# Perceiver block kernel: expert-weight loads cut into eight paced pieces, and the key-buffer fill moved behind the first layer norm

A Trainium2 kernel in raw Bass, reviewed for correctness before it was run.

## The reference

~~~python
import numpy as np
import jax
import jax.numpy as jnp
def _softmax(x, axis=-1):
    return jax.nn.softmax(x, axis=axis)
def _gelu(x):
    return jax.nn.gelu(x, approximate=True)
def _silu(x):
    return jax.nn.silu(x)
def _sigmoid(x):
    return jax.nn.sigmoid(x)
def _layernorm(x, axis=-1, eps=1e-05):
    m = jnp.mean(x, axis=axis, keepdims=True)
    v = jnp.var(x, axis=axis, keepdims=True)
    return (x - m) / jnp.sqrt(v + eps)
def _scatter_add(tgt, idx, src, axis=0):
    return tgt.at[idx].add(src)
def _segment_sum(src, seg, n):
    return jax.ops.segment_sum(src, seg, n)
kernel_name = 'mk_perceiver_d1_seqx_r8_b17c1d'
def setup_inputs(seed: int=0):
    np.random.seed(seed)
    _w = jnp.asarray
    def _rec_inputs():
        import jax
        import jax.numpy as jnp
        _rk = jax.random.key(seed)
        x = 7.22e-05 + 1 * jax.random.normal(jax.random.fold_in(_rk, 1), (2, 128, 128), jnp.float32)
        _lenS = 128 - jax.random.randint(jax.random.fold_in(_rk, 7), (2,), 0, max(1, 128 // 4) + 1, jnp.int32)
        _lenS2 = 2048 - jax.random.randint(jax.random.fold_in(_rk, 8), (2,), 0, max(1, 2048 // 4) + 1, jnp.int32)
        _ctx_1024P = jax.random.normal(jax.random.fold_in(_rk, 11), (2, 16, 128), jnp.float32)
        _ctx_1024c = jax.random.dirichlet(jax.random.fold_in(_rk, 511), 0.3 * jnp.ones((16,), jnp.float32), (2, 2048))
        _ctx_1024t = jnp.einsum('bsk,bkd->bsd', _ctx_1024c, _ctx_1024P)
        _ctx_1024t = _ctx_1024t * jax.lax.rsqrt(jnp.mean(jnp.square(_ctx_1024t)) + 1e-12) * 0.953939
        ctx_1024 = 4.13588e-05 + 0.999923 * (_ctx_1024t + 0.3 * jax.random.normal(jax.random.fold_in(_rk, 611), (2, 2048, 128), jnp.float32))
        return (x, ctx_1024)
    x, ctx_1024 = _rec_inputs()
    def _L0_xattn_setup():
        import jax, jax.numpy as jnp
        import numpy as np
        D_MODEL = 128
        NUM_HEADS = 16
        D_K = D_MODEL // NUM_HEADS
        CLAMP = 1000000000.0
        EPS = 1e-12
        def _split_heads(x):
            b, s, _ = x.shape
            return x.reshape(b, s, NUM_HEADS, D_K).transpose(0, 2, 1, 3)
        key = jax.random.key(seed)
        ks = jax.random.split(key, 11)
        B, S, D = (4, 256, D_MODEL)
        std = 1.0 / np.sqrt(D)
        inp = {'Q': jax.random.normal(ks[0], (B, S, D), jnp.float32), 'K': jax.random.normal(ks[1], (B, S, D), jnp.float32), 'V': jax.random.normal(ks[2], (B, S, D), jnp.float32), 'Wq': jax.random.normal(ks[3], (D, D), jnp.float32) * std, 'bq': jnp.zeros((D,), jnp.float32), 'Wk': jax.random.normal(ks[4], (D, D), jnp.float32) * std, 'bk': jnp.zeros((D,), jnp.float32), 'Wv': jax.random.normal(ks[5], (D, D), jnp.float32) * std, 'bv': jnp.zeros((D,), jnp.float32), 'Wo': jax.random.normal(ks[6], (D, D), jnp.float32) * std, 'bo': jnp.zeros((D,), jnp.float32)}
        return inp
    _L0_xattn_all = _L0_xattn_setup()
    _L0_xattn_in = {k: v for k, v in _L0_xattn_all.items() if k in ('Wq', 'bq', 'Wk', 'bk', 'Wv', 'bv', 'Wo', 'bo')}
    del _L0_xattn_all
    def _L0_attn_setup():
        import jax, jax.numpy as jnp
        import numpy as np
        import math
        DIM = 128
        NUM_HEADS = 16
        HEAD_DIM = DIM // NUM_HEADS
        MAX_BIAS = 8.0
        SCALE = HEAD_DIM ** (-0.5)
        def _alibi_slopes(n):
            def pow2(n):
                start = 2.0 ** (-2.0 ** (-(math.log2(n) - 3)))
                return [start * start ** i for i in range(n)]
            if math.log2(n).is_integer():
                return pow2(n)
            c = 2 ** math.floor(math.log2(n))
            return pow2(c) + _alibi_slopes(2 * c)[0::2][:n - c]
        def _rotate_half(t):
            t1, t2 = jnp.split(t, 2, axis=-1)
            return jnp.concatenate([-t2, t1], axis=-1)
        key = jax.random.key(seed)
        k1, k2, k3, k4 = jax.random.split(key, 4)
        B, N, C = (2, 256, DIM)
        x = jax.random.normal(k1, (B, N, C), dtype=jnp.float32)
        qkv_w = jax.random.normal(k2, (3 * C, C), dtype=jnp.float32) * C ** (-0.5)
        proj_w = jax.random.normal(k3, (C, C), dtype=jnp.float32) * C ** (-0.5)
        proj_b = jax.random.normal(k4, (C,), dtype=jnp.float32) * 0.01
        slopes = jnp.asarray(np.array(_alibi_slopes(NUM_HEADS), dtype=np.float32))
        return {'x': x, 'qkv_w': qkv_w, 'proj_w': proj_w, 'proj_b': proj_b, 'slopes': slopes}
    _L0_attn_all = _L0_attn_setup()
    _L0_attn_in = {k: v for k, v in _L0_attn_all.items() if k in ('qkv_w', 'proj_w', 'proj_b', 'slopes')}
    del _L0_attn_all
    def _L0_ffn_setup():
        import jax, jax.numpy as jnp
        import numpy as np
        B, L, D = (4, 64, 128)
        E, TOP_K = (16, 4)
        F = 4 * D
        key = jax.random.key(seed)
        ks = jax.random.split(key, 6)
        scale = 0.02
        return {'x': jax.random.normal(ks[0], (B, L, D), jnp.float32), 'keys': jax.random.normal(ks[1], (E, D), jnp.float32), 'w1': jax.random.normal(ks[2], (E, F, D), jnp.float32) * scale, 'b1': jnp.zeros((E, F), jnp.float32), 'w2': jax.random.normal(ks[3], (E, D, F), jnp.float32) * scale, 'b2': jnp.zeros((E, D), jnp.float32), 'rw': jax.random.normal(ks[4], (E, D), jnp.float32) * scale, 'rb': jnp.zeros((E,), jnp.float32)}
    _L0_ffn_all = _L0_ffn_setup()
    _L0_ffn_in = {k: v for k, v in _L0_ffn_all.items() if k in ('keys', 'w1', 'b1', 'w2', 'b2', 'rw', 'rb')}
    del _L0_ffn_all
    return {'x': x, 'ctx_1024': ctx_1024, 'L0_xattn_Wq': _L0_xattn_in['Wq'], 'L0_xattn_bq': _L0_xattn_in['bq'], 'L0_xattn_Wk': _L0_xattn_in['Wk'], 'L0_xattn_bk': _L0_xattn_in['bk'], 'L0_xattn_Wv': _L0_xattn_in['Wv'], 'L0_xattn_bv': _L0_xattn_in['bv'], 'L0_xattn_Wo': _L0_xattn_in['Wo'], 'L0_xattn_bo': _L0_xattn_in['bo'], 'L0_attn_qkv_w': _L0_attn_in['qkv_w'], 'L0_attn_proj_w': _L0_attn_in['proj_w'], 'L0_attn_proj_b': _L0_attn_in['proj_b'], 'L0_attn_slopes': _L0_attn_in['slopes'], 'L0_ffn_keys': _L0_ffn_in['keys'], 'L0_ffn_w1': _L0_ffn_in['w1'], 'L0_ffn_b1': _L0_ffn_in['b1'], 'L0_ffn_w2': _L0_ffn_in['w2'], 'L0_ffn_b2': _L0_ffn_in['b2'], 'L0_ffn_rw': _L0_ffn_in['rw'], 'L0_ffn_rb': _L0_ffn_in['rb']}
def reference(x, ctx_1024, L0_xattn_Wq, L0_xattn_bq, L0_xattn_Wk, L0_xattn_bk, L0_xattn_Wv, L0_xattn_bv, L0_xattn_Wo, L0_xattn_bo, L0_attn_qkv_w, L0_attn_proj_w, L0_attn_proj_b, L0_attn_slopes, L0_ffn_keys, L0_ffn_w1, L0_ffn_b1, L0_ffn_w2, L0_ffn_b2, L0_ffn_rw, L0_ffn_rb):
    import jax
    import jax.numpy as jnp
    def _L0_xattn_ref(Q, K, V, Wq, bq, Wk, bk, Wv, bv, Wo, bo):
        import jax, jax.numpy as jnp
        import numpy as np
        D_MODEL = 128
        NUM_HEADS = 16
        D_K = D_MODEL // NUM_HEADS
        CLAMP = 1000000000.0
        EPS = 1e-12
        def _split_heads(x):
            b, s, _ = x.shape
            return x.reshape(b, s, NUM_HEADS, D_K).transpose(0, 2, 1, 3)
        Qh = _split_heads(Q @ Wq.T + bq)
        Kh = _split_heads(K @ Wk.T + bk)
        Vh = _split_heads(V @ Wv.T + bv)
        scale = jnp.sqrt(jnp.asarray(D_K, Qh.dtype))
        scores = jnp.einsum('bhqd,bhkd->bhqk', Qh, Kh) / scale
        scores = scores - jnp.max(scores, axis=-1, keepdims=True)
        scores = jnp.clip(scores, -CLAMP, CLAMP)
        attn = jax.nn.softmax(scores, axis=-1)
        attn = jnp.clip(attn, EPS, None)
        attn = attn / jnp.sum(attn, axis=-1, keepdims=True)
        ctx = jnp.einsum('bhqk,bhkd->bhqd', attn, Vh)
        b, h, s, dk = ctx.shape
        ctx = ctx.transpose(0, 2, 1, 3).reshape(b, s, D_MODEL)
        return ctx @ Wo.T + bo
    def _L0_attn_ref(x, qkv_w, proj_w, proj_b, slopes):
        import jax, jax.numpy as jnp
        import numpy as np
        import math
        DIM = 128
        NUM_HEADS = 16
        HEAD_DIM = DIM // NUM_HEADS
        MAX_BIAS = 8.0
        SCALE = HEAD_DIM ** (-0.5)
        def _alibi_slopes(n):
            def pow2(n):
                start = 2.0 ** (-2.0 ** (-(math.log2(n) - 3)))
                return [start * start ** i for i in range(n)]
            if math.log2(n).is_integer():
                return pow2(n)
            c = 2 ** math.floor(math.log2(n))
            return pow2(c) + _alibi_slopes(2 * c)[0::2][:n - c]
        def _rotate_half(t):
            t1, t2 = jnp.split(t, 2, axis=-1)
            return jnp.concatenate([-t2, t1], axis=-1)
        B, N, C = x.shape
        H, D = (NUM_HEADS, HEAD_DIM)
        qkv = (x @ qkv_w.T).reshape(B, N, 3, H, D).transpose(2, 0, 3, 1, 4)
        q, k, v = (qkv[0], qkv[1], qkv[2])
        inv_freq = 1.0 / 10000.0 ** (jnp.arange(0, D, 2, dtype=jnp.float32) / D)
        freqs = jnp.arange(N, dtype=jnp.float32)[:, None] * inv_freq[None, :]
        sin = jnp.tile(jnp.sin(freqs), (1, 2))
        cos = jnp.tile(jnp.cos(freqs), (1, 2))
        q = q * cos + _rotate_half(q) * sin
        k = k * cos + _rotate_half(k) * sin
        attn = jnp.einsum('bhqd,bhkd->bhqk', q, k) * SCALE
        pos = jnp.arange(N, dtype=jnp.float32)
        diff = pos[None, :] - pos[:, None]
        diff = jnp.where(diff > 0, 0.0, diff)
        alibi = diff[None, :, :] * slopes[:, None, None] * MAX_BIAS
        attn = attn + alibi[None]
        w = jax.nn.softmax(attn, axis=-1)
        out = jnp.einsum('bhqk,bhkd->bhqd', w, v)
        out = out.transpose(0, 2, 1, 3).reshape(B, N, C)
        return out @ proj_w.T + proj_b
    def _L0_ffn_ref(x, keys, w1, b1, w2, b2, rw, rb):
        import jax, jax.numpy as jnp
        import numpy as np
        B, L, D = (4, 64, 128)
        E, TOP_K = (16, 4)
        F = 4 * D
        diff = x[:, :, None, :] - keys
        dist2 = jnp.sum(diff * diff, axis=-1)
        logits = -dist2 + jnp.einsum('bld,ed->ble', x, rw) + rb
        topv, topi = jax.lax.top_k(logits, TOP_K)
        w = jax.nn.softmax(topv, axis=-1)
        hidden = jax.nn.gelu(jnp.einsum('bld,efd->blef', x, w1) + b1, approximate=False)
        exp_out = jnp.einsum('blef,edf->bled', hidden, w2) + b2
        sel = jnp.take_along_axis(exp_out, topi[..., None], axis=2)
        fused = jnp.sum(w[..., None] * sel, axis=2)
        return fused
    x = x + _L0_xattn_ref(_layernorm(x, axis=-1), ctx_1024, ctx_1024, L0_xattn_Wq, L0_xattn_bq, L0_xattn_Wk, L0_xattn_bk, L0_xattn_Wv, L0_xattn_bv, L0_xattn_Wo, L0_xattn_bo)
    x = x + _L0_attn_ref(_layernorm(x, axis=-1), L0_attn_qkv_w, L0_attn_proj_w, L0_attn_proj_b, L0_attn_slopes)
    x = x + _L0_ffn_ref(_layernorm(x, axis=-1), L0_ffn_keys, L0_ffn_w1, L0_ffn_b1, L0_ffn_w2, L0_ffn_b2, L0_ffn_rw, L0_ffn_rb)
    return x
_drawn_inputs = setup_inputs
def setup_inputs(seed=0):
    import zlib
    import numpy as np
    out = dict(_drawn_inputs(seed))
    spreads = {'L0_xattn_bq': (0.0, 0.294),
     'L0_xattn_bk': (0.0, 2.0),
     'L0_xattn_bv': (0.0, 0.1),
     'L0_xattn_bo': (0.0, 0.1),
     'L0_ffn_b1': (0.0, 0.43),
     'L0_ffn_b2': (0.0, 0.1),
     'L0_ffn_rb': (0.0, 2.0)}
    factors = {'L0_attn_proj_b': 6.533, 'L0_ffn_rw': 8.0}
    for name, (base, spread) in spreads.items():
        noise = np.random.default_rng([zlib.crc32(name.encode()), seed]).standard_normal(out[name].shape)
        drawn = base * np.exp(spread * noise) if base else spread * noise
        out[name] = jnp.asarray(drawn.astype(out[name].dtype))
    for name, factor in factors.items():
        out[name] = (out[name] * factor).astype(out[name].dtype)
    return out
~~~

## The kernel before

This version passed the check below.

Parts that the change does not touch are left out, as marked.

~~~python
import numpy as np
import concourse.bass as bass
from concourse import mybir
from contextlib import ExitStack
B, S, D, H = 2, 128, 128, 16
DK = D // H
CTX = 2048
E, F, TOP = 16, 512, 4
FC = F // 128
NK = CTX // 128
PAIRS = H // 2
GH = 4
NG = H // GH
HALF = 64
M_ROWS = 3
TERM0 = 16
TERMS = [(0, 0), (0, 1), (0, 2), (1, 0), (1, 1), (2, 0)]
STACKS = [(0, 0, 2), (0, 2, PAIRS), (1, 0, PAIRS)]
K_RUNS = [(0, 3), (3, 2), (5, 1)]
SCALE = DK ** -0.5
LN_EPS = 1e-5
CLIP = 1e-12
MAX_BIAS = 8.0
MINUS_ONES2 = 0xBF80BF80 - (1 << 32)
def build(nc, x, ctxT, wq, wk, wv, wo, bqk, bv, bo, qkvw, projw, projb, slopes,
          keysT, w1, b1, w2, b2, rwT, rb, ident_in, blocks_in, rot_in, dist_in, tri_in, quart_in, sumrow_in, sel3_in, out):
    fp32, bf16, i32 = mybir.dt.float32, mybir.dt.bfloat16, mybir.dt.int32
    ALU, ACT, AX = mybir.AluOpType, mybir.ActivationFunctionType, mybir.AxisListType
    with ExitStack() as es:
        def sb(name, shape, dt=fp32):
            return es.enter_context(nc.sbuf_tensor(name, shape, dt))
        def sem(name):
            return es.enter_context(nc.semaphore(name))
# ... lines 34 to 48 left out
        bvB, boB, pbB, slB = (sb(n, [128, w]) for n, w in (("bvB", D), ("boB", D), ("pbB", D), ("slB", H)))
        w1s = sb("w1s", [128, E * F])
        b1s = sb("b1s", [128, E * FC])
        b2s = sb("b2s", [E, D])
        keys_s, rw_s = sb("keys_s", [128, E]), sb("rw_s", [128, E])
# ... lines 54 to 61 left out
        qr = sb("qr", [128, B * S])
        qp = sb("qp", [128, len(TERMS), B * S], bf16)
        NE = 4
        ex = sb("ex", [128, NE, 512])
        mx2 = sb("mx2", [128, B, H, 4])
        mx = sb("mx", [128, B, H])
        mxr = sb("mxr", [128, GH])
        mpad = sb("mpad", [128, 2, GH // 2, 128], bf16)
        oS = sb("oS", [128, B, 512])
        zero = sb("zero", [128, 8])
        expo = sb("expo", [128, 64])
        st = sb("st", [128, B, 6])
        mv = sb("mv", [128, B, 2])
        rstd = sb("rstd", [128, B])
        xn = sb("xn", [128, B, D])
        xT = sb("xT", [128, B * S])
        rec = sb("rec", [128, B, H])
        cn = sb("cn", [128, B, D])
        cnT = sb("cnT", [128, B * S])
        qsq = sb("qsq", [128, B * S])
        blbk = sb("blbk", [128, H])
        kmaxc = sb("kmaxc", [B * H, 1])
        kbc = sb("kbc", [B * H, 128])
        count = sb("count", [128, B])
        fk = sb("fk", [128, 2, 128], bf16)
        fq = sb("fq", [128, 2, 2, 128], bf16)
        fv = sb("fv", [128, GH, DK + 1])
        fo = sb("fo", [128, 128])
        facc = sb("facc", [128, 128])
        sm = sb("sm", [128, B, H])
        sl8 = sb("sl8", [128, H])
        qT = sb("qT", [128, B, 128])
        kq = sb("kq", [128, B, GH, 128])
        rope0 = sb("rope0", [128, 3, 2 * D])
        neg = sb("neg", [128, 128])
        gk = sb("gk", [128, E])
        ksq2 = sb("ksq2", [128, E])
        lg = sb("lg", [128, B, E])
        lmx = sb("lmx", [128, B])
        x2s = sb("x2s", [128, B])
        rk = sb("rk", [128, B, E])
        wr = sb("wr", [128, B, E])
        wsum = sb("wsum", [128, B])
        wT = sb("wT", [E, B * S])
        sel3 = sb("sel3", [3 * E, E])
        sel3b = sb("sel3b", [3 * E, E], bf16)
        wr3 = sb("wr3", [128, B, 3, E], bf16)
        wrr = sb("wrr", [128, B, E])
        w3T = sb("w3T", [3 * E, B * S], bf16)
        nrm = sb("nrm", [128, B, H])
        qbk = sb("qbk", [128, B, H])
        sumq = sb("sumq", [128, B, H])
        low = sb("low", [128, B, H])
        onec = sb("onec", [128, 128])
        flag = sb("flag", [1, B], i32)
        parts_d = nc.dram_tensor("parts_d", [B, 2, 3, DK * PAIRS, CTX], bf16).ap()
        qparts_d = nc.dram_tensor("qparts_d", [2, len(TERMS), DK * PAIRS, B * S], bf16).ap()
        kflat = kst[:].rearrange("p b r k -> p (b r k)").bitcast(fp32)
        w2s = kflat[:, 0:E * FC * D].rearrange("p (n d) -> p n d", d=D)
        sc = [v.rearrange("p (h k) -> p h k", h=H) for v in (cT[:, 1, :], kflat[:, 12288:14336])]
        pT = [cT[:, b, :].rearrange("p (h k) -> p h k", h=H) for b in range(B)]
        cflat = cT[:].rearrange("p b k -> p (b k)")
        rope = [rope0[:], kflat[:, 8192:8192 + 6 * D].rearrange("p (t n) -> p t n", t=3)]
        rankw = [kflat[:, 10240 + 512 * n:10752 + 512 * n].rearrange("p (b e f) -> p b e f", b=B, e=E) for n in range(2)]
        yT = kflat[:, 12288:12544]
        fe, fC = kr[:, 0, 0:512], kr[:, 0, 512:1024]
        kp = w1s[:, 0:6144].bitcast(bf16).rearrange("p (n t k) -> p n t k", n=2 * B, t=3)
        ksq = ex[:].rearrange("p n k -> p (n k)").bitcast(bf16).rearrange("p (n k) -> p n k", n=2 * NG)
        hid = [cflat[:, 1024 * i:1024 * (i + 1)].rearrange("p (f t) -> p f t", f=FC) for i in range(4)]
        ps = es.enter_context(nc.psum_tensor("ps", [128, 8, 512], fp32))
        d_x, d_w, d_wq, d_wv, d_q, d_wt, d_w2, d_out, d_const, d_bl, d_bv = (sem("d_" + n) for n in (
            "x", "w", "wq", "wv", "q", "wt", "w2", "out", "const", "bl", "bv"))
        d_c0 = sem("d_c00")
        d_c = [sem(f"d_c{n}") for n in range(2 * B)]
        d_kb = [sem(f"d_kb{n}") for n in range(len(STACKS))]
        d_kd = [sem(f"d_kd{n}") for n in range(2 * B)]
        d_qd = sem("d_qd")
        d_fg, d_fc, d_fs = ([sem(f"d_{n}{b}") for b in range(B)] for n in ("fg", "fc", "fs"))
        f_C, f_Cc, f_sc, f_ex, f_max, f_pv, f_add, f_end, f_clr = ([sem(f"s_f_{n}{b}") for b in range(B)] for n in (
            "C", "Cc", "sc", "ex", "max", "pv", "add", "end", "clr"))
        s = {n: sem("s_" + n) for n in (
            "dve", "pool", "init", "rstd", "xn", "xT", "xTc", "q", "qf", "qparts", "kproj", "k0", "kr", "kparts",
            "ksq", "kn", "kmx", "v", "vau", "unitA", "redA", "mpad", "mT", "mrow", "scB", "exp", "pv", "blk", "kmxT",
            "ones", "v2", "zb", "va", "selb", "nrm", "lowa", "okc", "tab", "qkv", "rope", "qkT", "qkTc", "s2", "sc2",
            "ex2", "pT", "pTd", "pTa", "pv2", "lgt", "rex", "wts", "wTp", "wTc", "up", "gelu", "wb", "mul", "down",
            "yc", "yt", "oS", "oT", "bnd", "bndq", "cnt", "flag", "cn", "cnT", "cnTc", "o", "x1")}
        block = es.enter_context(nc.Block())
        def ring_jobs():
            out = []
            for u in range(8 * B * NG):
                out.append(("unit", u))
                if u % 8 == 0 and u:
                    out.append(("turn", u // 8 - 1))
            out.append(("turn", B * NG - 1))
            return out
        JOBS = ring_jobs()
        SLOT = {job: i % 2 for i, job in enumerate(JOBS)}
        BEFORE = {job: JOBS[i - 2] for i, job in enumerate(JOBS) if i >= 2}
        N_UNITS = 8 * B * NG
        TILES = B * NG * NK // 2
        def unit_of(u):
            g = u // 8
            return g // NG, 2 * (g % NG) + (u % 8) // 4, u % 4
        N_CONST = 17
        LEAD = 2
        AHEAD = 4
        TAIL = [2, 7]
        kst_v = kst[:].rearrange("p b r k -> p (b r) k")
        vau_v = vau[:].rearrange("p c h d -> p (c h) d")
        oS_v = oS[:].rearrange("p b n -> p (b n)")
        CHECK = TILES - 8 - LEAD
        def bad_rows(eng, b):
            eng.wait_ge(s["flag"], b + 1)
            return eng.value_load(flag[0:1, b:b + 1], min_val=0, max_val=128)
        def clip_moves(sp, b):
            with sp.If(bad_rows(sp, b)):
                with sp.Fori(0, NG) as n:
                    for r in range(2):
                        sp.dma_start(fq[:, r], qst[:, bass.ds(2 * n + r, 1), :, b * S:(b + 1) * S]
                                     .rearrange("p r a n -> p (r a) n")).then_inc(d_fg[b], 16)
                    sp.dma_start(fo[:], oS[:, b, bass.ds(128 * n, 128)]).then_inc(d_fg[b], 16)
                    with sp.Fori(0, NK) as c:
                        it = n * NK + c
                        sp.wait_ge(f_pv[b], it + 1)
                        sp.dma_start(fk[:], kst[:, b, bass.ds(2 * n, 2), bass.ds(128 * c, 128)]).then_inc(d_fc[b], 16)
                        sp.dma_start(fv[:], vau_v[:, bass.ds(c * H + n * GH + b * NK * H, GH), :]).then_inc(d_fc[b], 16)
                    sp.wait_ge(f_add[b], (n + 1) * NK)
                    sp.dma_start(oS[:, b, bass.ds(128 * n, 128)], facc[:]).then_inc(d_fs[b], 16)
                sp.wait_ge(d_fs[b], NG * 16)
                sp.wait_ge(f_end[b], 1)
        @block.sync
        def _(sp):
            sp.dma_start(wks[:], wk).then_inc(d_w, 16)
            sp.dma_start(cT[:, 0, 0:512], ctxT[0, :, 0:512]).then_inc(d_c0, 16)
            sp.dma_start(cT[:, 0, 512:1024], ctxT[0, :, 512:1024]).then_inc(d_c[0], 16)
            sp.dma_start(xs[:], x.rearrange("b s d -> s b d")).then_inc(d_x, 16)
            sp.dma_start(cols[:, 0:2], bqk).then_inc(d_w, 16)
            sp.dma_start(ident[:], ident_in).then_inc(d_x, 16)
            sp.dma_start(wqs[:], wq).then_inc(d_wq, 16)
            sp.dma_start(cT[:, 0, 1024:CTX], ctxT[0, :, 1024:CTX]).then_inc(d_c[1], 16)
            sp.dma_start(cT[:, 1, 0:1024], ctxT[1, :, 0:1024]).then_inc(d_c[2], 16)
            sp.dma_start(wvs[:], wv).then_inc(d_wv, 16)
            sp.dma_start(cT[:, 1, 1024:CTX], ctxT[1, :, 1024:CTX]).then_inc(d_c[3], 16)
            def parts_out(n):
                b, k0 = n // 2, 1024 * (n % 2)
                sp.wait_ge(s["kparts"], n + 1)
                for a in range(2):
                    sp.dma_start(parts_d[b, a, :, :, k0:k0 + 1024].rearrange("t r n -> r t n"), kp[HALF * a:HALF * a + HALF, n])\
                        .then_inc(d_kd[n], 16)
            def stack(i, parities=(0, 1)):
                b, p0, p1 = STACKS[i]
                sp.wait_ge(s["ones"], 2 * (b + 1))
                sp.wait_ge(d_kd[2 * b], 32)
                sp.wait_ge(d_kd[2 * b + 1], 32)
                for a in parities:
                    for t0, m in K_RUNS:
                        r0 = HALF * a + TERM0 + DK * t0
                        src = parts_d[b, a, 0:m].rearrange("t (d p) n -> (t d) p n", d=DK)
                        sp.dma_start(kst[r0:r0 + DK * m, b, p0:p1, :], src[:, p0:p1, :]).then_inc(d_kb[i], 16)
            parts_out(0)
            parts_out(1)
            sp.wait_ge(s["qparts"], 1)
            for a in range(2):
                sp.dma_start(qparts_d[a].rearrange("t r n -> r t n"), qp[HALF * a:HALF * a + HALF]).then_inc(d_qd, 16)
            stack(0, [0])
            sp.wait_ge(s["init"], 1)
            sp.wait_ge(d_qd, 32)
            for a in range(2):
                r0 = HALF * a + TERM0
                sp.dma_start(qst[r0:HALF * a + HALF, :, a, :],
                             qparts_d[a].rearrange("t (d p) n -> (t d) p n", d=DK)).then_inc(d_q, 16)
            stack(0, [1])
            stack(1)
            parts_out(2)
            parts_out(3)
            stack(2)
            for n in range(2 * B):
                sp.wait_ge(d_kd[n], 32)
            for n in range(4):
                sp.dma_start(w1s[:, n * E * F // 4:(n + 1) * E * F // 4], w1[:, n * E * F // 4:(n + 1) * E * F // 4])\
                    .then_inc(d_wt, 16)
            clip_moves(sp, 0)
            sp.wait_ge(s["scB"], NG * NK)
            for n in range(4):
                sp.dma_start(w2s[:, 16 * n:16 * n + 16, :], w2[:, 16 * n:16 * n + 16, :]).then_inc(d_w2, 16)
            clip_moves(sp, 1)
            sp.wait_ge(s["x1"], 1)
            sp.dma_start(out.rearrange("b s d -> s b d"), xs[:]).then_inc(d_out, 16)
            sp.wait_ge(d_out, 16)
        @block.gpsimd
        def _(pool):
            chain = [0]
            def link(ins):
                chain[0] += 1
                ins.then_inc(s["pool"], 1)
                pool.wait_ge(s["pool"], chain[0])
            def rstds(n, b0=0, b1=B):
                pool.wait_ge(s["rstd"], 2 * n + 1)
                pool.tensor_tensor(rstd[:, b0:b1], rstd[:, b0:b1], expo[:, b0:b1], ALU.pow).then_inc(s["rstd"], 1)
            pool.dma_start(blocks[:], blocks_in).then_inc(d_bl, 16)
            pool.dma_start(bvB[:], bv.broadcast_to([128, D])).then_inc(d_bv, 16)
            def ones(n):
                pool.memset(kst[:, n // 2, :, 1024 * (n % 2):1024 * (n % 2) + 1024].bitcast(i32), MINUS_ONES2).then_inc(s["ones"], 1)
            link(pool.memset(expo[:, 0:B], -0.5))
            link(pool.memset(expo[:, 32:64], 0.5))
            ones(0)
            rstds(0)
            for n in range(1, 2 * B):
                ones(n)
            link(pool.memset(onec[:], 1.0))
            link(pool.memset(mpad[:].bitcast(i32), 0))
            link(pool.memset(vau[:, :, :, DK:DK + 1], 1.0))
            pool.sem_inc(s["init"], 1)
            for n in range(B * NK // 4):
                if n == 0:
                    pool.wait_ge(d_bv, 16)
                pool.wait_ge(s["va"], n + 1)
                v4 = vau[:, 4 * n:4 * n + 4, :, 0:DK]
                pool.tensor_tensor(v4, v4, bvB[:].rearrange("p (h d) -> p h d", h=H).unsqueeze(1).broadcast_to([128, 4, H, DK]),
                                   ALU.add).then_inc(s["vau"], 1)
            pool.wait_ge(s["nrm"], 1)
            n32 = nrm[:].rearrange("p b h -> p (b h)")
            pool.tensor_tensor(n32, n32, expo[:, 32:64], ALU.pow).then_inc(s["nrm"], 1)
            for dst, src in ((wos[:], wo), (boB[:], bo.broadcast_to([128, D])), (qkvs[:], qkvw), (projs[:], projw),
                             (pbB[:], projb.broadcast_to([128, D])), (slB[:], slopes.broadcast_to([128, H])),
                             (rot[:], rot_in), (dist[:], dist_in), (tri[:], tri_in), (quart[:], quart_in), (sumrow[:], sumrow_in),
                             (b1s[:], b1), (b2s[:], b2), (keys_s[:], keysT), (rw_s[:], rwT), (rb_s[:], rb), (sel3[:], sel3_in)):
                pool.dma_start(dst, src).then_inc(d_const, 16)
            pool.wait_ge(d_const, 16 * N_CONST)
            link(pool.tensor_scalar(sl8[:], slB[:], MAX_BIAS, None, ALU.mult))
            link(pool.tensor_tensor(alibi[:], dist[:].unsqueeze(1).broadcast_to([128, H, 128]),
                                    sl8[:].unsqueeze(2).broadcast_to([128, H, 128]), ALU.mult))
            link(pool.memset(neg[:], -1.0))
            link(pool.tensor_scalar(gk[:], keys_s[:], 2.0, None, ALU.mult))
            link(pool.tensor_tensor(gk[:], gk[:], rw_s[:], ALU.add))
            link(pool.tensor_tensor(ksq2[:], keys_s[:], keys_s[:], ALU.mult))
            link(pool.tensor_tensor(xs[:], xs[:], boB[:].unsqueeze(1).broadcast_to([128, B, D]), ALU.add))
            pool.sem_inc(s["tab"], 1)
            rstds(1, 0, 1)
            rstds(2, 1, 2)
            rstds(3, 0, 1)
            rstds(4, 1, 2)
        @block.vector
        def _(dve):
            chain = [0]
            def link(ins):
                chain[0] += 1
                ins.then_inc(s["dve"], 1)
                dve.wait_ge(s["dve"], chain[0])
            def variances(bs):
                for b in bs:
                    last = dve.bn_stats(st[:, b, :], xs[:, b, :])
                link(last)
                for b in bs:
                    last = dve.bn_aggr(mv[:, b, :], st[:, b, :])
                link(last)
                b0, b1 = bs[0], bs[-1] + 1
                dve.tensor_scalar(rstd[:, b0:b1], mv[:, b0:b1, 1], LN_EPS, None, ALU.add).then_inc(s["rstd"], 1)
            def normed(n, bs):
                dve.wait_ge(s["rstd"], 2 * n + 2)
                for b in bs:
                    last = dve.tensor_scalar(xn[:, b, :], xs[:, b, :], mv[:, b, 0:1], rstd[:, b:b + 1],
                                             ALU.subtract, ALU.mult)
                last.then_inc(s["xn"], 1)
            def normed_turned(n, bs, src):
                dve.wait_ge(s["xT"], n + 1)
                dve.tensor_copy(xT[:, bs[0] * S:(bs[-1] + 1) * S], src).then_inc(s["xTc"], 1)
            def layer_norm(n):
                bs = range(B)
                variances(bs)
                normed(n, bs)
                normed_turned(n, bs, ps[:, 7, 0:B * S])
            dve.memset(qst[:].bitcast(i32), 0).then_inc(s["init"], 1)
            dve.wait_ge(d_x, 32)
            link(dve.tensor_copy(identb[:], ident[:]))
            layer_norm(0)
            def k_parts(n):
                k3 = [kp[:, n, t, :] for t in range(3)]
                rest = kr[:, n % 2]
                dve.wait_ge(s["k0"], 2 * (n + 1))
                if n == 0:
                    dve.wait_ge(d_w, 16 * 2)
                if n >= 2:
                    dve.wait_ge(s["kparts"], n - 1)
                dve.scalar_tensor_tensor(out=rest, in0=ps[:, 2 * (n % 2):2 * (n % 2) + 2, :].rearrange("p a k -> p (a k)"),
                                         scalar=cols[:, 1:2], in1=k3[0], op0=ALU.add, op1=ALU.subtract).then_inc(s["kr"], 1)
                dve.wait_ge(s["kr"], n + 1)
                link(dve.tensor_copy(k3[1], rest))
                dve.tensor_tensor(k3[2], rest, k3[1], ALU.subtract).then_inc(s["kparts"], 1)
            k_parts(0)
            k_parts(1)
            dve.wait_ge(s["qf"], 2)
            link(dve.tensor_tensor(qr[:], qf[:], qp[:, 0, :], ALU.subtract))
            link(dve.tensor_copy(qp[:, 3:5, :], qr[:].unsqueeze(1).broadcast_to([128, 2, B * S])))
            dve.tensor_tensor(qp[:, 5, :], qr[:], qp[:, 3, :], ALU.subtract).then_inc(s["qparts"], 1)
            dve.wait_ge(d_bl, 16)
            dve.tensor_copy(blocksb[:], blocks[:]).then_inc(s["blk"], 1)
            for n in range(2, 2 * B):
                k_parts(n)
            def norms_max():
                dve.wait_ge(s["kn"], 1)
                dve.tensor_reduce(out=kmx[:].rearrange("p (b h) -> p b h", b=B), in_=ps[:, 6, :].rearrange("p (b c h) -> p b h c", b=B, h=H),
                                  axis=AX.X, op=ALU.max).then_inc(s["kmx"], 1)
                dve.tensor_tensor(qsq[:], qf[:], qf[:], ALU.mult)
                dve.tensor_scalar(blbk[:], blocks[:], cols[:, 1:2], None, ALU.mult).then_inc(s["bndq"], 1)
            def norms_over_all():
                dve.wait_ge(s["kmxT"], 1)
                link(dve.tensor_reduce(out=kmaxc[:], in_=ps[0:B * H, 3, 0:128], axis=AX.X, op=ALU.max))
                dve.tensor_scalar(kbc[:], kmaxc[:].broadcast_to([B * H, 128]), 1.02, None, ALU.mult).then_inc(s["bnd"], 1)
# ... lines 371 to 538 left out
            x2 = qsq[:].rearrange("p (b d) -> p b d", b=B)
            link(dve.tensor_tensor(x2, xn[:], xn[:], ALU.mult))
            link(dve.tensor_reduce(out=x2s[:], in_=x2, axis=AX.X, op=ALU.add))
            dve.wait_ge(s["lgt"], 1)
# ... lines 543 to 572 left out
            for e in range(E):
                dve.wait_ge(s["gelu"], FC * (e + 1))
                dve.wait_ge(s["wb"], e + 1)
                dve.tensor_tensor(hid[e % AHEAD], hid[e % AHEAD],
                                  ps[:, 4 + e % 2, 0:B * S].unsqueeze(1).broadcast_to([128, FC, B * S]), ALU.mult)\
                    .then_inc(s["mul"], 1)
            dve.wait_ge(s["down"], E)
# ... lines 580 to 583 left out
        def _(act):
# ... lines 585 to 694 left out
            for e in range(E):
                if e >= AHEAD:
                    act.wait_ge(s["down"], e - AHEAD + 1)
                for n in range(FC):
                    act.wait_ge(s["up"], 2 * e + n // 2 + 1)
                    act.activation(hid[e % AHEAD][:, n, :], ps[:, (2 * e + n // 2) % 4, 256 * (n % 2):256 * (n % 2) + 256], ACT.Gelu,
                                   bias=b1s[:, FC * e + n:FC * e + n + 1]).then_inc(s["gelu"], 1)
        @block.tensor
        def _(pe):
# ... lines 704 to 747 left out
            keys(1)
            pe.wait_ge(s["xn"], 1)
            for b in range(B):
                last = pe.transpose(ps[:, 7, b * S:(b + 1) * S], xn[:, b, :], ident[:])
            last.then_inc(s["xT"], 1)
            keys(2)
# ... lines 754 to 772 left out
            def unit(u):
# ... lines 774 to 779 left out
                for i, (bs, p0, _) in enumerate(STACKS):
                    if (bs, p0, 0) == (b, pair, f):
                        pe.wait_ge(d_kb[i], 32 * len(K_RUNS))
                slot_free(("unit", u))
                for a in range(2):
# ... lines 785 to 894 left out
            def turn_normed(b):
                pe.wait_ge(s["xn"], b + 2)
                pe.transpose(ps[:, 4 * b + 1, 256:384], xn[:, b, :], ident[:]).then_inc(s["xT"], 1)
            def project_qkv(b):
                pe.wait_ge(s["xTc"], b + 2)
# ... lines 900 to 913 left out
                    turn_heads(0)
                if t == CHECK + 5:
                    project_out(0)
                if t == CHECK + 6:
                    turn_normed(0)
                if t == CHECK + 7:
                    project_qkv(0)
                if t == CHECK + 8:
                    turn_qk(0)
            for t in range(TILES):
                scores(t)
                if t % 8 == 7 and t + 1 < TILES:
                    turn(t // 8 + 1)
                if t + 8 + LEAD < N_UNITS:
                    unit(t + 8 + LEAD)
                if t:
                    values(t - 1)
                first_batch(t)
            values(TILES - 1)
            def scores2(u):
                b, n = u // NG, u % NG
                r = slice(32 * n, 32 * n + 32)
                if n == 0:
                    pe.wait_ge(s["qkTc"], b + 1)
                if n == 2:
                    pe.wait_ge(s["v2"], b + 1)
                pe.matmul(ps[:, u, :], qT[r, b, :], kq[r, b].rearrange("p h k -> p (h k)"),
                          start=True, stop=True, tile_position=(32 * n, 0)).then_inc(s["s2"], 1)
            def turn_weights(u):
                pe.wait_ge(s["ex2"], u + 1)
                for j in range(GH):
                    last = pe.transpose(ps[:, u, 128 * j:128 * j + 128], sc[u // NG][:, GH * (u % NG) + j, :], ident[:])
                last.then_inc(s["pT"], 1)
            def attend(u):
                b, n = u // NG, u % NG
                if u % 2:
                    pe.wait_ge(s["pTa"], u // 2 + 1)
                else:
                    pe.wait_ge(s["pTd"], u // 2 + 1)
                for j in range(GH):
                    last = pe.matmul(ps[32 * j:32 * j + DK + 1, 4 * b, 128 * n:128 * n + 128], vau[:, b, GH * n + j, :],
                                     pT[b][:, GH * n + j, :], start=True, stop=True, tile_position=(0, 32 * j))
                if n == NG - 1:
                    last.then_inc(s["pv2"], 1)
            def turn_heads2(b):
                pe.wait_ge(s["cn"], B + b + 1)
                pe.transpose(ps[:, TAIL[b], 0:128], cn[:, b, :], ident[:]).then_inc(s["cnT"], 1)
            def project_out2(b):
                pe.wait_ge(s["cnTc"], B + b + 1)
                pe.matmul(ps[:, TAIL[b], 128:256], cnT[:, b * S:(b + 1) * S], projs[:], start=True, stop=True).then_inc(s["o"], 1)
            def turn_normed2(b):
                pe.wait_ge(s["xn"], B + b + 2)
                pe.transpose(ps[:, TAIL[b], 256:384], xn[:, b, :], ident[:]).then_inc(s["xT"], 1)
            def up_part(e, b, n0):
                for n in (n0, n0 + 1):
                    f0, c0 = F * e + 128 * n, 256 * (n % 2) + S * b
                    last = pe.matmul(ps[:, (2 * e + n // 2) % 4, c0:c0 + S], w1s[:, f0:f0 + 128], xT[:, b * S:(b + 1) * S],
                                     start=True, stop=True)
                if b == B - 1:
                    last.then_inc(s["up"], 1)
            def turn_sums2(b):
                pe.wait_ge(s["oS"], B + b + 1)
                for n in range(NG):
                    last = pe.transpose(ps[:, 4 * b + 1, 128 * n:128 * n + 128], oS[:, b, 128 * n:128 * n + 128], ident[:])
                last.then_inc(s["oT"], 1)
            scores2(0)
            sums_out(1)
            scores2(1)
            count_good(1)
            scores2(2)
            clip_path(1)
            turn_weights(0)
            turn_heads(1)
            scores2(3)
            project_out(1)
            turn_weights(1)
            attend(0)
            turn_normed(1)
            turn_weights(2)
            attend(1)
            project_qkv(1)
            turn_weights(3)
            attend(2)
            turn_qk(1)
            attend(3)
            for u in range(4, 7):
                scores2(u)
            turn_weights(4)
            scores2(7)
            turn_weights(5)
            attend(4)
            turn_sums2(0)
            turn_weights(6)
            attend(5)
            turn_heads2(0)
            turn_weights(7)
            project_out2(0)
            attend(6)
            attend(7)
            turn_normed2(0)
            turn_sums2(1)
            pe.wait_ge(d_wt, 16 * 4)
            pe.wait_ge(s["xTc"], 4)
            up_part(0, 0, 0)
            turn_heads2(1)
            up_part(0, 0, 2)
            project_out2(1)
            pe.wait_ge(s["tab"], 1)
            logits = [ps[:, 6, E * b:E * (b + 1)] for b in range(B)]
            pe.matmul(ps[:, 6, 0:B * E], neg[:], ksq2[:].unsqueeze(1).broadcast_to([128, B, E]), start=True, stop=False)
            pe.matmul(ps[:, 6, 0:B * E], onec[0:1, :], rb_s[:].unsqueeze(1).broadcast_to([1, B, E]), start=False, stop=False)
            up_part(1, 0, 0)
            up_part(1, 0, 2)
            turn_normed2(1)
            for b in range(B):
                pe.wait_ge(s["xTc"], 4 + b)
                last = pe.matmul(logits[b], xT[:, b * S:(b + 1) * S], gk[:], start=False, stop=(b == B - 1))
            last.then_inc(s["lgt"], 1)
            def up(e):
                if e >= 2:
                    pe.wait_ge(s["gelu"], FC * (e - 1))
                for n in range(FC):
                    f0 = F * e + 128 * n
                    last = pe.matmul(ps[:, (2 * e + n // 2) % 4, 256 * (n % 2):256 * (n % 2) + 256], w1s[:, f0:f0 + 128], xT[:],
                                     start=True, stop=True)
                    if n % 2:
                        last.then_inc(s["up"], 1)
            def weights(e):
                if e >= 2:
                    pe.wait_ge(s["mul"], e - 1)
                if e == 1:
                    pe.wait_ge(s["wTc"], 2)
                pe.matmul(ps[:, 4 + e % 2, 0:B * S], sel3b[:, e:e + 1].broadcast_to([3 * E, 128]), w3T[:], start=True, stop=True)\
                    .then_inc(s["wb"], 1)
            def down(e):
                pe.wait_ge(s["mul"], e + 1)
                for n in range(FC):
                    last = pe.matmul(ps[:, 6, 0:B * S], w2s[:, FC * e + n, :], hid[e % AHEAD][:, n, :],
                                     start=False, stop=(e == E - 1 and n == FC - 1))
                last.then_inc(s["down"], 1)
            for e in range(2):
                up_part(e, 1, 0)
                up_part(e, 1, 2)
            up(2)
            pe.wait_ge(s["wts"], 1)
            for b in range(B):
                last = pe.transpose(ps[0:3 * E, 5, b * S // 2:(b + 1) * S // 2].bitcast(bf16),
                                    wr3[:, b].rearrange("p t e -> p (t e)"), identb[:])
            last.then_inc(s["wTp"], 1)
            for b in range(B):
                last = pe.transpose(ps[0:E, 7, b * S:(b + 1) * S], wr[:, b, :], ident[:])
            last.then_inc(s["wTp"], 1)
            pe.wait_ge(s["selb"], 1)
            pe.wait_ge(s["wTc"], 1)
            weights(0)
            up(3)
            pe.wait_ge(s["wTc"], 2)
            pe.matmul(ps[:, 6, 0:B * S], b2s[:], wT[:], start=True, stop=False)
            pe.wait_ge(d_w2, 16 * 4)
            for e in range(E):
                if e + 1 < E:
                    weights(e + 1)
                down(e)
                if e + AHEAD < E:
                    up(e + AHEAD)
            pe.wait_ge(s["yc"], 1)
            for b in range(B):
                last = pe.transpose(ps[:, 7, D * b:D * b + D], yT[:, b * S:(b + 1) * S], ident[:])
            last.then_inc(s["yt"], 1)
ROWS = np.arange(D).reshape(PAIRS, 2, DK).transpose(1, 2, 0).reshape(D)
def shape_tables():
    ident = np.eye(128, dtype=np.float32)
    blocks = np.eye(H, dtype=np.float32)[ROWS // DK]
    inv = (np.float32(1.0) / np.float32(10000.0) ** (np.arange(0, DK, 2, dtype=np.float32) / np.float32(DK)))
    freqs = np.arange(S, dtype=np.float32)[:, None] * inv[None, :].astype(np.float32)
    sin, cos = np.sin(freqs), np.cos(freqs)
    rot = np.stack([np.concatenate([cos, cos], 1), np.concatenate([-sin, sin], 1)], 1).astype(np.float32)
    pos = np.arange(S, dtype=np.float32)
    dist = np.minimum(pos[None, :] - pos[:, None], 0).astype(np.float32)
    tri = np.broadcast_to(np.tril(np.ones((E, E), np.float32), -1)[None], (128, E, E)).copy()
    quart = np.tile(np.repeat(np.eye(GH, dtype=np.float32), DK, axis=0), (NG, 1))
    sumrow = np.zeros((128, GH), np.float32)
    sumrow[32 * np.arange(GH) + DK, np.arange(GH)] = 1
    return {"ident": ident, "blocks": blocks, "rot": rot, "dist": dist, "tri": tri, "quart": quart, "sumrow": sumrow, "sel3": np.tile(np.eye(E, dtype=np.float32), (3, 1)),}
def kernel(**inputs):
    import numpy as _np
    import concourse.bacc as _bacc
    from concourse import mybir as _mybir
    from concourse.bass_utils import run_bass_kernel_spmd as _run
    i = {k: _np.asarray(v) for k, v in inputs.items()}
    p = "L0_xattn_"
    arrays = {
        "x": i["x"],
        "ctxT": i["ctx_1024"].transpose(0, 2, 1),
        "wq": i[p + "Wq"][ROWS].T, "wk": i[p + "Wk"][ROWS].T, "wv": i[p + "Wv"].T, "wo": i[p + "Wo"].T,
        "bqk": _np.stack([i[p + "bq"][ROWS], i[p + "bk"][ROWS]], axis=1), "bv": i[p + "bv"][None], "bo": i[p + "bo"][None],
        "qkvw": i["L0_attn_qkv_w"].T, "projw": i["L0_attn_proj_w"].T, "projb": i["L0_attn_proj_b"][None],
        "slopes": i["L0_attn_slopes"][None],
        "keysT": i["L0_ffn_keys"].T,
        "w1": i["L0_ffn_w1"].transpose(2, 0, 1).reshape(D, E * F),
        "b1": i["L0_ffn_b1"].reshape(E * FC, 128).T,
        "w2": i["L0_ffn_w2"].reshape(E, D, FC, 128).transpose(3, 0, 2, 1).reshape(128, E * FC, D),
        "b2": i["L0_ffn_b2"], "rwT": i["L0_ffn_rw"].T, "rb": i["L0_ffn_rb"][None],
        **shape_tables(),
    }
    nc = _bacc.Bacc("TRN2", target_bir_lowering=False, num_devices=1)
    feed, args = {}, []
    for name, a in arrays.items():
        feed["in_" + name] = _np.ascontiguousarray(a)
        args.append(nc.dram_tensor("in_" + name, a.shape, _mybir.dt.from_np(a.dtype), kind="ExternalInput").ap())
    args.append(nc.dram_tensor("out_x", (B, S, D), _mybir.dt.float32, kind="ExternalOutput").ap())
    build(nc, *args)
    return _run(nc, [feed], core_ids=[0]).results[0]["out_x"]
~~~

## The change

The expert weights `w1` and `w2` are now loaded in `N_W = 8` pieces instead of 4. Each piece from the third on waits on the load semaphore, so that about two pieces are in flight at a time and other transfers on the shared DMA engines are not stuck behind a long burst. The `w1` load also waits until the last key stack has landed. On the Pool engine, all four `ones` fills of `kst` now follow the first `rstds(0)` and the first normalisation, so that they do not compete with the Vector engine's work on the critical path.

~~~diff
--- before.py
+++ after.py
@@ -163,8 +163,9 @@
             g = u // 8
             return g // NG, 2 * (g % NG) + (u % 8) // 4, u % 4
         N_CONST = 17
         LEAD = 2
+        N_W = 8
         AHEAD = 4
         TAIL = [2, 7]
         kst_v = kst[:].rearrange("p b r k -> p (b r) k")
         vau_v = vau[:].rearrange("p c h d -> p (c h) d")
@@ -236,15 +237,21 @@
             parts_out(3)
             stack(2)
             for n in range(2 * B):
                 sp.wait_ge(d_kd[n], 32)
-            for n in range(4):
-                sp.dma_start(w1s[:, n * E * F // 4:(n + 1) * E * F // 4], w1[:, n * E * F // 4:(n + 1) * E * F // 4])\
+            sp.wait_ge(d_kb[2], 32 * len(K_RUNS))
+            for n in range(N_W):
+                if n >= 2:
+                    sp.wait_ge(d_wt, 16 * (n - 1))
+                sp.dma_start(w1s[:, n * E * F // N_W:(n + 1) * E * F // N_W], w1[:, n * E * F // N_W:(n + 1) * E * F // N_W])\
                     .then_inc(d_wt, 16)
             clip_moves(sp, 0)
             sp.wait_ge(s["scB"], NG * NK)
-            for n in range(4):
-                sp.dma_start(w2s[:, 16 * n:16 * n + 16, :], w2[:, 16 * n:16 * n + 16, :]).then_inc(d_w2, 16)
+            for n in range(N_W):
+                if n >= 2:
+                    sp.wait_ge(d_w2, 16 * (n - 1))
+                m = E * FC // N_W
+                sp.dma_start(w2s[:, m * n:m * n + m, :], w2[:, m * n:m * n + m, :]).then_inc(d_w2, 16)
             clip_moves(sp, 1)
             sp.wait_ge(s["x1"], 1)
             sp.dma_start(out.rearrange("b s d -> s b d"), xs[:]).then_inc(d_out, 16)
             sp.wait_ge(d_out, 16)
@@ -263,11 +270,11 @@
             def ones(n):
                 pool.memset(kst[:, n // 2, :, 1024 * (n % 2):1024 * (n % 2) + 1024].bitcast(i32), MINUS_ONES2).then_inc(s["ones"], 1)
             link(pool.memset(expo[:, 0:B], -0.5))
             link(pool.memset(expo[:, 32:64], 0.5))
-            ones(0)
             rstds(0)
-            for n in range(1, 2 * B):
+            pool.wait_ge(s["xn"], 1)
+            for n in range(2 * B):
                 ones(n)
             link(pool.memset(onec[:], 1.0))
             link(pool.memset(mpad[:].bitcast(i32), 0))
             link(pool.memset(vau[:, :, :, DK:DK + 1], 1.0))
@@ -1011,9 +1018,9 @@
             attend(6)
             attend(7)
             turn_normed2(0)
             turn_sums2(1)
-            pe.wait_ge(d_wt, 16 * 4)
+            pe.wait_ge(d_wt, 16 * N_W)
             pe.wait_ge(s["xTc"], 4)
             up_part(0, 0, 0)
             turn_heads2(1)
             up_part(0, 0, 2)
@@ -1068,9 +1075,9 @@
             weights(0)
             up(3)
             pe.wait_ge(s["wTc"], 2)
             pe.matmul(ps[:, 6, 0:B * S], b2s[:], wT[:], start=True, stop=False)
-            pe.wait_ge(d_w2, 16 * 4)
+            pe.wait_ge(d_w2, 16 * N_W)
             for e in range(E):
                 if e + 1 < E:
                     weights(e + 1)
                 down(e)
~~~

## The check

The check is the build for the chip, then a run in the instruction-level simulator with its race detector on. The run must end, and the outputs must be finite and agree with the reference within bounds. The ways it can end:

A. it passes
B. a data race: two accesses to the same memory (SBUF, PSUM or DRAM) that nothing orders, a PSUM bank conflict among them
C. a semaphore race: a wait that different increments can meet, or an increment or clear that is not ordered with a wait and can change what the wait sees
D. deadlock or hang: instructions wait on each other for ever, whether the build finds the cycle, the simulator stops, or the run times out
E. NaN or inf turns up in an output or on the way
F. wrong values: finite, but they differ from the reference by more than the check allows
G. a read of memory that was never written or still holds another tile's data, or an access out of bounds
H. the build refuses the kernel: no space, an operand or instruction that the hardware rules do not allow, or a check of the builder such as low-precision accumulation
I. the chip stops the program with an error

## The review, before the run

**Load semaphores (least trusted).** SP runs `if n >= 2: sp.wait_ge(d_wt, 16 * (n - 1))` before piece n. Every piece adds 16 to the same `d_wt`.

- At n = 2 the wait is for 16. Pieces 0 and 1 are both issued with nothing between them, so up to 32 can arrive. Piece 0 alone, piece 1 alone, or a part of each can meet the wait.
- At n = 3 the wait is for 32, with 48 possible from pieces 0, 1 and 2. Since the earlier wait did not say which piece had landed, several sets of increments can meet this one too.
- The pattern repeats up to n = 7 (wait for 96, 112 issued), and again for `d_w2`.

The pieces share a queue, but that does not order their completions. The Trainium skill, "DMA: Bandwidth & Descriptors", says completion is not FIFO per issuing engine. It also says that two DMAs in flight on one semaphore can fill each other's count, and it asks for one semaphore per in-flight slot.

No data depends on these intermediate waits. The pieces write disjoint columns, and PE reads only after the full total. The values would therefore be right, but a checker that demands a definite set of increments behind each wait will reject the wait itself.

The other visible DMA waits avoid this. `d_c` and `d_kd` have one semaphore per chunk and `d_kb` one per stack. `d_x`, `d_qd`, `d_const` and the old `d_wt`/`d_w2` are waited on only at their full totals. The clip loop consumes each chunk before issuing the next. The paced loads are the only visible partial waits with two transfers open.

**Final counts.** Eight pieces give 128. PE waits `16 * N_W` = 128 on both semaphores, so PE's reads of `w1s` and `w2s` are ordered after every piece. Safe.

**Slices.** `w1`: 8192 / 8 = 1024 columns per piece, with all 8192 covered. `w2`: `m = 64 // 8 = 8` rows per piece, with 64 covered. Safe.

**w1s over kp.** `kp` aliases the first 6144 columns of `w1s`. The waits on all four `d_kd[n]` at 32 still precede the load. The new `d_kb[2]` wait is for 96, and `stack(2)` issues 2 × 3 DMAs of 16, which is the full total. Safe.

**w2s over kst, batch 0.** The load still follows `clip_moves(sp, 0)` and `s["scB"] >= 64`. Columns 0 to 8191 of `kflat` are exactly batch 0. Unchanged and safe.

**Pool reorder.** The new `pool.wait_ge(s["xn"], 1)` is met by DVE's `normed(0, ...)`. That needs `rstd >= 2`, which Pool supplies in `rstds(0)` just before. DVE's path to that increment needs only `d_x` and its own chain, so there is no cycle. DVE alone increments `xn`, in order, so this wait has one meaning.

**ones against stack.** Pool still issues four fills in order n = 0 to 3. SP waits `ones >= 2 * (b + 1)` before stacking keys, so the fill of batch b precedes its DMA writes. Safe.

**init.** SP's wait for 1 must mean DVE's `qst` memset. Pool's `sem_inc` comes after `rstds(0)`, which waits for a later DVE instruction. Pool cannot be the first to increment. Safe.

**Deadlock on SP.** The added waits depend only on DMAs already issued. The clip moves may start later, but nothing those DMAs need waits on them.

**Numerics, space, legality.** No arithmetic, dtype or tensor changes, and no semaphore is added.

The remaining doubt is whether the detector treats transfers of one queue as completing in order. If it does, this version passes.

Chances: A 27%, B 3%, C 65%, D 2%, E 0.5%, F 0.5%, G 0.5%, H 1%, I 0.5%.

Forecast: C.

## The result

The version failed with a semaphore race.

~~~text
SemaphoreRace: SP (I-120) waits for semaphore $105 d_wt >= 16, which can be met by SP (I-117) (incremented it to 16) and also by SP (I-118) (incremented it to 32): on hardware the wait may pass after either.
~~~

## The repair

A later version passed the same check. Against the failing version:

~~~diff
--- before.py
+++ after.py
@@ -123,25 +123,26 @@
         cflat = cT[:].rearrange("p b k -> p (b k)")
         rope = [rope0[:], kflat[:, 8192:8192 + 6 * D].rearrange("p (t n) -> p t n", t=3)]
         rankw = [kflat[:, 10240 + 512 * n:10752 + 512 * n].rearrange("p (b e f) -> p b e f", b=B, e=E) for n in range(2)]
         yT = kflat[:, 12288:12544]
         fe, fC = kr[:, 0, 0:512], kr[:, 0, 512:1024]
         kp = w1s[:, 0:6144].bitcast(bf16).rearrange("p (n t k) -> p n t k", n=2 * B, t=3)
         ksq = ex[:].rearrange("p n k -> p (n k)").bitcast(bf16).rearrange("p (n k) -> p n k", n=2 * NG)
         hid = [cflat[:, 1024 * i:1024 * (i + 1)].rearrange("p (f t) -> p f t", f=FC) for i in range(4)]
         ps = es.enter_context(nc.psum_tensor("ps", [128, 8, 512], fp32))
-        d_x, d_w, d_wq, d_wv, d_q, d_wt, d_w2, d_out, d_const, d_bl, d_bv = (sem("d_" + n) for n in (
-            "x", "w", "wq", "wv", "q", "wt", "w2", "out", "const", "bl", "bv"))
+        d_x, d_w, d_wq, d_wv, d_q, d_out, d_const, d_bl, d_bv = (sem("d_" + n) for n in (
+            "x", "w", "wq", "wv", "q", "out", "const", "bl", "bv"))
         d_c0 = sem("d_c00")
         d_c = [sem(f"d_c{n}") for n in range(2 * B)]
         d_kb = [sem(f"d_kb{n}") for n in range(len(STACKS))]
         d_kd = [sem(f"d_kd{n}") for n in range(2 * B)]
         d_qd = sem("d_qd")
+        d_wt, d_w2 = ([sem(f"d_{n}{lane}") for lane in range(2)] for n in ("w1p", "w2p"))
         d_fg, d_fc, d_fs = ([sem(f"d_{n}{b}") for b in range(B)] for n in ("fg", "fc", "fs"))
         f_C, f_Cc, f_sc, f_ex, f_max, f_pv, f_add, f_end, f_clr = ([sem(f"s_f_{n}{b}") for b in range(B)] for n in (
             "C", "Cc", "sc", "ex", "max", "pv", "add", "end", "clr"))
         s = {n: sem("s_" + n) for n in (
             "dve", "pool", "init", "rstd", "xn", "xT", "xTc", "q", "qf", "qparts", "kproj", "k0", "kr", "kparts",
             "ksq", "kn", "kmx", "v", "vau", "unitA", "redA", "mpad", "mT", "mrow", "scB", "exp", "pv", "blk", "kmxT",
             "ones", "v2", "zb", "va", "selb", "nrm", "lowa", "okc", "tab", "qkv", "rope", "qkT", "qkTc", "s2", "sc2",
             "ex2", "pT", "pTd", "pTa", "pv2", "lgt", "rex", "wts", "wTp", "wTc", "up", "gelu", "wb", "mul", "down",
             "yc", "yt", "oS", "oT", "bnd", "bndq", "cnt", "flag", "cn", "cnT", "cnTc", "o", "x1")}
@@ -235,28 +236,28 @@
             stack(1)
             parts_out(2)
             parts_out(3)
             stack(2)
             for n in range(2 * B):
                 sp.wait_ge(d_kd[n], 32)
             sp.wait_ge(d_kb[2], 32 * len(K_RUNS))
             for n in range(N_W):
                 if n >= 2:
-                    sp.wait_ge(d_wt, 16 * (n - 1))
+                    sp.wait_ge(d_wt[n % 2], 16 * (n // 2))
                 sp.dma_start(w1s[:, n * E * F // N_W:(n + 1) * E * F // N_W], w1[:, n * E * F // N_W:(n + 1) * E * F // N_W])\
-                    .then_inc(d_wt, 16)
+                    .then_inc(d_wt[n % 2], 16)
             clip_moves(sp, 0)
             sp.wait_ge(s["scB"], NG * NK)
             for n in range(N_W):
                 if n >= 2:
-                    sp.wait_ge(d_w2, 16 * (n - 1))
+                    sp.wait_ge(d_w2[n % 2], 16 * (n // 2))
                 m = E * FC // N_W
-                sp.dma_start(w2s[:, m * n:m * n + m, :], w2[:, m * n:m * n + m, :]).then_inc(d_w2, 16)
+                sp.dma_start(w2s[:, m * n:m * n + m, :], w2[:, m * n:m * n + m, :]).then_inc(d_w2[n % 2], 16)
             clip_moves(sp, 1)
             sp.wait_ge(s["x1"], 1)
             sp.dma_start(out.rearrange("b s d -> s b d"), xs[:]).then_inc(d_out, 16)
             sp.wait_ge(d_out, 16)
         @block.gpsimd
         def _(pool):
             chain = [0]
             def link(ins):
                 chain[0] += 1
@@ -1013,19 +1014,20 @@
             turn_weights(6)
             attend(5)
             turn_heads2(0)
             turn_weights(7)
             project_out2(0)
             attend(6)
             attend(7)
             turn_normed2(0)
             turn_sums2(1)
-            pe.wait_ge(d_wt, 16 * N_W)
+            for lane in range(2):
+                pe.wait_ge(d_wt[lane], 16 * N_W // 2)
             pe.wait_ge(s["xTc"], 4)
             up_part(0, 0, 0)
             turn_heads2(1)
             up_part(0, 0, 2)
             project_out2(1)
             pe.wait_ge(s["tab"], 1)
             logits = [ps[:, 6, E * b:E * (b + 1)] for b in range(B)]
             pe.matmul(ps[:, 6, 0:B * E], neg[:], ksq2[:].unsqueeze(1).broadcast_to([128, B, E]), start=True, stop=False)
             pe.matmul(ps[:, 6, 0:B * E], onec[0:1, :], rb_s[:].unsqueeze(1).broadcast_to([1, B, E]), start=False, stop=False)
@@ -1070,19 +1072,20 @@
             for b in range(B):
                 last = pe.transpose(ps[0:E, 7, b * S:(b + 1) * S], wr[:, b, :], ident[:])
             last.then_inc(s["wTp"], 1)
             pe.wait_ge(s["selb"], 1)
             pe.wait_ge(s["wTc"], 1)
             weights(0)
             up(3)
             pe.wait_ge(s["wTc"], 2)
             pe.matmul(ps[:, 6, 0:B * S], b2s[:], wT[:], start=True, stop=False)
-            pe.wait_ge(d_w2, 16 * N_W)
+            for lane in range(2):
+                pe.wait_ge(d_w2[lane], 16 * N_W // 2)
             for e in range(E):
                 if e + 1 < E:
                     weights(e + 1)
                 down(e)
                 if e + AHEAD < E:
                     up(e + AHEAD)
             pe.wait_ge(s["yc"], 1)
             for b in range(B):
                 last = pe.transpose(ps[:, 7, D * b:D * b + D], yT[:, b * S:(b + 1) * S], ident[:])
~~~

## Which parts matter

Each of these was run through the same check:

- the repair without its part at lines 132 to 133 (from `d_x, d_w, d_wq, d_wv, d_q, d_wt, d_w2, d_out, d_const, d_bl, d_bv = (s`) of the failing version: passed the check

## Why

The fault is in the paced load of `w1`. SP runs this loop with `N_W = 8`:

`if n >= 2: sp.wait_ge(d_wt, 16 * (n - 1))`

followed by a `dma_start` that ends in `.then_inc(d_wt, 16)`. All eight pieces add to one semaphore.

The reported wait is for `>= 16`. Since `16 * (n - 1)` equals 16 only at n = 2, this is the first paced trip. At that point SP has issued pieces 0 and 1 with no wait between them, so 32 can arrive.

The message names two increments that meet the wait: SP (I-117), which brought the semaphore to 16, and SP (I-118), which brought it to 32. These can only be pieces 0 and 1, the only `d_wt` increments issued before that wait. In the simulated run I-117 counted first. Nothing in the code forces that order. If I-118 lands first, the same wait passes while piece 0 is still in flight.

The same arithmetic holds on later trips. At n = 3 the wait is for 32 with 48 issued, and at n = 7 it is for 96 with 112 issued. The `d_w2` loop has the same form. The tool output shows only the first wait, so whether it would report the others separately is not shown.

The repair gives each parity its own semaphore. `d_wt` and `d_w2` become lists of two, the increment becomes `.then_inc(d_wt[n % 2], 16)`, and the wait becomes `sp.wait_ge(d_wt[n % 2], 16 * (n // 2))`. Counted out for `d_wt`:

- n = 2 waits lane 0 for 16, with only piece 0 issued there.
- n = 3 waits lane 1 for 16, with only piece 1 issued there.
- n = 4 and n = 5 wait for 32, with two pieces issued on the lane.
- n = 6 and n = 7 wait for 48, with three pieces issued on the lane.

Every wait now asks for the full amount issued on its lane, so only one set of increments can meet it. The PE waits follow: each lane gets four pieces, and `16 * N_W // 2` is 64.

This is a cure and not a silenced check. Piece n now starts only after piece n − 2 has landed. The failing version could start it with any mixture of earlier completions that reached the awaited count.

The edit that drops `d_wt` and `d_w2` from the tuple of single semaphores has no part in the cure. The repair without that edit passed. The later list assignment rebinds both names, so only two unused semaphores stay behind.

The eight-way split, the `d_kb[2]` wait and the moved `ones` fills are all still present in the repaired version, which passed, so they are not enough by themselves to cause this failure. The runs do not settle whether splitting only `d_wt` would pass. Removing the intermediate waits, which also leaves only full-total waits, is not run.

## On a chip

The wait could be met by either piece on the chip as well, since the Trainium skill, "DMA: Bandwidth & Descriptors", says completion is not FIFO per issuing engine and that two open DMAs on one semaphore can fill each other's count. By the code, the harm would be looser pacing and not wrong data: the pieces write disjoint columns, and PE waits for the full 128 before it reads `w1s` or `w2s`. No run on a chip is shown.

## The review in hindsight

The review named the fault, the trip and the letter. The deciding step was to compare, for each trip, the awaited value with the amount already issued: "Pieces 0 and 1 are both issued with nothing between them, so up to 32 can arrive." The tool reported that case, at `>= 16`.

A second step kept the forecast on C. The review separated data safety from the wait's own meaning: "No data depends on these intermediate waits." It then asked whether the wait had one definite set of increments behind it. Stopping at the disjoint columns and the full final total would have led to A.

The stated doubt, "whether the detector treats transfers of one queue as completing in order", is answered by the message: both DMAs are listed under SP, and the checker still counts either as able to meet the wait.

The review's trace of the Pool reorder and of the `w1s` and `kst` aliases fits the passing repair, which keeps those changes. Its claim about `d_w2` is consistent with the repair but is not confirmed by the tool output, which shows only a `d_wt` wait.

## What to carry to other kernels

When a change adds pacing to a stream of DMAs, write down for each wait the value awaited and the total that any engine can have issued on that semaphore before the wait passes. If the total is larger, different transfers may be able to meet the wait, even when all come from one engine and no data depends on it. Give each in-flight slot its own semaphore, so that every wait asks for everything issued on it so far. Then recount the final consumer's waits per semaphore.
